# Shorter path through the last routing batch: own PSUM banks and four feature-major slots, with the pad writes gathered on one queue and the block table overlaid in BIG

A Trainium2 kernel in raw Bass, reviewed for correctness before it was run.

## The reference

~~~python
import numpy as np
import jax
import jax.numpy as jnp
def _softmax(x, axis=-1):
    return jax.nn.softmax(x, axis=axis)
def _gelu(x):
    return jax.nn.gelu(x, approximate=True)
def _silu(x):
    return jax.nn.silu(x)
def _sigmoid(x):
    return jax.nn.sigmoid(x)
def _layernorm(x, axis=-1, eps=1e-05):
    m = jnp.mean(x, axis=axis, keepdims=True)
    v = jnp.var(x, axis=axis, keepdims=True)
    return (x - m) / jnp.sqrt(v + eps)
def _scatter_add(tgt, idx, src, axis=0):
    return tgt.at[idx].add(src)
def _segment_sum(src, seg, n):
    return jax.ops.segment_sum(src, seg, n)
kernel_name = 'mk_xattn_ffn_d1_seqx_r8_43a415'
def setup_inputs(seed: int=0):
    np.random.seed(seed)
    _w = jnp.asarray
    def _rec_inputs():
        import jax
        import jax.numpy as jnp
        _rk = jax.random.key(seed)
        x = -0.0002928 + 1 * jax.random.normal(jax.random.fold_in(_rk, 1), (128, 64, 128), jnp.float32)
        _lenS = 64 - jax.random.randint(jax.random.fold_in(_rk, 7), (128,), 0, max(1, 64 // 4) + 1, jnp.int32)
        _lenS2 = 64 - jax.random.randint(jax.random.fold_in(_rk, 8), (128,), 0, max(1, 64 // 4) + 1, jnp.int32)
        _ctx_1024P = jax.random.normal(jax.random.fold_in(_rk, 11), (128, 16, 128), jnp.float32)
        _ctx_1024c = jax.random.dirichlet(jax.random.fold_in(_rk, 511), 0.3 * jnp.ones((16,), jnp.float32), (128, 64))
        _ctx_1024t = jnp.einsum('bsk,bkd->bsd', _ctx_1024c, _ctx_1024P)
        _ctx_1024t = _ctx_1024t * jax.lax.rsqrt(jnp.mean(jnp.square(_ctx_1024t)) + 1e-12) * 0.953939
        ctx_1024 = -1.39393e-06 + 0.999914 * (_ctx_1024t + 0.3 * jax.random.normal(jax.random.fold_in(_rk, 611), (128, 64, 128), jnp.float32))
        return (x, ctx_1024)
    x, ctx_1024 = _rec_inputs()
    def _L0_xattn_setup():
        import jax, jax.numpy as jnp
        import numpy as np
        D_MODEL = 128
        NUM_HEADS = 16
        D_K = D_MODEL // NUM_HEADS
        def _split_heads(x, B, S):
            return x.reshape(B, S, NUM_HEADS, D_K).transpose(0, 2, 1, 3)
        key = jax.random.key(seed)
        ks = jax.random.split(key, 12)
        B, S, D = (2, 256, D_MODEL)
        s = 1.0 / np.sqrt(D)
        inp = {'Q': jax.random.normal(ks[0], (B, S, D), jnp.float32), 'K': jax.random.normal(ks[1], (B, S, D), jnp.float32), 'V': jax.random.normal(ks[2], (B, S, D), jnp.float32), 'Wq': jax.random.normal(ks[3], (D, D), jnp.float32) * s, 'bq': jax.random.normal(ks[4], (D,), jnp.float32) * s, 'Wk': jax.random.normal(ks[5], (D, D), jnp.float32) * s, 'bk': jax.random.normal(ks[6], (D,), jnp.float32) * s, 'Wv': jax.random.normal(ks[7], (D, D), jnp.float32) * s, 'bv': jax.random.normal(ks[8], (D,), jnp.float32) * s, 'Wo': jax.random.normal(ks[9], (D, D), jnp.float32) * s, 'bo': jax.random.normal(ks[10], (D,), jnp.float32) * s}
        return inp
    _L0_xattn_all = _L0_xattn_setup()
    _L0_xattn_in = {k: v for k, v in _L0_xattn_all.items() if k in ('Wq', 'bq', 'Wk', 'bk', 'Wv', 'bv', 'Wo', 'bo')}
    del _L0_xattn_all
    def _L0_ffn_setup():
        import jax, jax.numpy as jnp
        import numpy as np
        D_MODEL, D_FF, N_EXP = (128, 512, 8)
        key = jax.random.key(seed)
        ks = jax.random.split(key, 8)
        s = lambda fan_in: 1.0 / np.sqrt(fan_in)
        x = jax.random.normal(ks[0], (4, 256, D_MODEL), dtype=jnp.float32)
        Wr = jax.random.uniform(ks[1], (N_EXP, D_MODEL), jnp.float32, -s(D_MODEL), s(D_MODEL))
        br = jax.random.uniform(ks[2], (N_EXP,), jnp.float32, -s(D_MODEL), s(D_MODEL))
        W1 = jax.random.uniform(ks[3], (N_EXP, D_FF, D_MODEL), jnp.float32, -s(D_MODEL), s(D_MODEL))
        b1 = jax.random.uniform(ks[4], (N_EXP, D_FF), jnp.float32, -s(D_MODEL), s(D_MODEL))
        W2 = jax.random.uniform(ks[5], (N_EXP, D_MODEL, D_FF), jnp.float32, -s(D_FF), s(D_FF))
        b2 = jax.random.uniform(ks[6], (N_EXP, D_MODEL), jnp.float32, -s(D_FF), s(D_FF))
        return {'x': x, 'Wr': Wr, 'br': br, 'W1': W1, 'b1': b1, 'W2': W2, 'b2': b2}
    _L0_ffn_all = _L0_ffn_setup()
    _L0_ffn_in = {k: v for k, v in _L0_ffn_all.items() if k in ('Wr', 'br', 'W1', 'b1', 'W2', 'b2')}
    del _L0_ffn_all
    return {'x': x, 'ctx_1024': ctx_1024, 'L0_xattn_Wq': _L0_xattn_in['Wq'], 'L0_xattn_bq': _L0_xattn_in['bq'], 'L0_xattn_Wk': _L0_xattn_in['Wk'], 'L0_xattn_bk': _L0_xattn_in['bk'], 'L0_xattn_Wv': _L0_xattn_in['Wv'], 'L0_xattn_bv': _L0_xattn_in['bv'], 'L0_xattn_Wo': _L0_xattn_in['Wo'], 'L0_xattn_bo': _L0_xattn_in['bo'], 'L0_ffn_Wr': _L0_ffn_in['Wr'], 'L0_ffn_br': _L0_ffn_in['br'], 'L0_ffn_W1': _L0_ffn_in['W1'], 'L0_ffn_b1': _L0_ffn_in['b1'], 'L0_ffn_W2': _L0_ffn_in['W2'], 'L0_ffn_b2': _L0_ffn_in['b2']}
def reference(x, ctx_1024, L0_xattn_Wq, L0_xattn_bq, L0_xattn_Wk, L0_xattn_bk, L0_xattn_Wv, L0_xattn_bv, L0_xattn_Wo, L0_xattn_bo, L0_ffn_Wr, L0_ffn_br, L0_ffn_W1, L0_ffn_b1, L0_ffn_W2, L0_ffn_b2):
    import jax
    import jax.numpy as jnp
    def _L0_xattn_ref(Q, K, V, Wq, bq, Wk, bk, Wv, bv, Wo, bo):
        import jax, jax.numpy as jnp
        import numpy as np
        D_MODEL = 128
        NUM_HEADS = 16
        D_K = D_MODEL // NUM_HEADS
        def _split_heads(x, B, S):
            return x.reshape(B, S, NUM_HEADS, D_K).transpose(0, 2, 1, 3)
        B, S, D = Q.shape
        q = _split_heads(Q @ Wq.T + bq, B, S)
        k = _split_heads(K @ Wk.T + bk, B, S)
        v = _split_heads(V @ Wv.T + bv, B, S)
        scale = 1.0 / np.sqrt(D_K).astype(np.float32)
        scores = jnp.einsum('bhqd,bhkd->bhqk', q, k) * scale
        probs = jax.nn.softmax(scores, axis=-1)
        out = jnp.einsum('bhqk,bhkd->bhqd', probs, v)
        out = out.transpose(0, 2, 1, 3).reshape(B, S, D)
        return out @ Wo.T + bo
    def _L0_ffn_ref(x, Wr, br, W1, b1, W2, b2):
        import jax, jax.numpy as jnp
        import numpy as np
        D_MODEL, D_FF, N_EXP = (128, 512, 8)
        B, S, D = x.shape
        xf = x.reshape(-1, D)
        logits = xf @ Wr.T + br
        expert_idx = jnp.argmax(logits, axis=-1)
        h = jax.nn.relu(jnp.einsum('td,efd->etf', xf, W1) + b1[:, None, :])
        y = jnp.einsum('etf,edf->etd', h, W2) + b2[:, None, :]
        out = y[expert_idx, jnp.arange(xf.shape[0])]
        return out.reshape(B, S, D)
    x = x + _L0_xattn_ref(_layernorm(x, axis=-1), ctx_1024, ctx_1024, L0_xattn_Wq, L0_xattn_bq, L0_xattn_Wk, L0_xattn_bk, L0_xattn_Wv, L0_xattn_bv, L0_xattn_Wo, L0_xattn_bo)
    x = x + _L0_ffn_ref(_layernorm(x, axis=-1), L0_ffn_Wr, L0_ffn_br, L0_ffn_W1, L0_ffn_b1, L0_ffn_W2, L0_ffn_b2)
    return x
_drawn_inputs = setup_inputs
def setup_inputs(seed=0):
    import zlib
    import numpy as np
    out = dict(_drawn_inputs(seed))
    spreads = {}
    factors = {'L0_xattn_bk': 8.0, 'L0_ffn_b1': 3.258}
    for name, (base, spread) in spreads.items():
        noise = np.random.default_rng([zlib.crc32(name.encode()), seed]).standard_normal(out[name].shape)
        drawn = base * np.exp(spread * noise) if base else spread * noise
        out[name] = jnp.asarray(drawn.astype(out[name].dtype))
    for name, factor in factors.items():
        out[name] = (out[name] * factor).astype(out[name].dtype)
    return out
~~~

## The kernel before

This version passed the check below.

Parts that the change does not touch are left out, as marked.

~~~python
import concourse.bass as bass
from concourse import mybir
from contextlib import ExitStack
import numpy as np
P = 128
D = 128
SEQ = 64
BATCH = 128
TOK = BATCH * SEQ
NT = TOK // P
GT = 4
NG = NT // GT
GW = GT * P
H = 16
DK = D // H
HP = H // 2
E = 8
F = 512
FC = F // P
CAP = TOK + P
NB = TOK // P + E - 1
PADS = NB - TOK // P
ROWS = E * CAP + PADS * P
KR = 4
ST = 8
NS = NT // ST
RR = 8
ID, MU, RS = D, D + 1, D + 2
RW = D + 4
WEW = F + FC + D
EPS = 1e-5
SCALE = float(1.0 / np.sqrt(np.float32(DK)))
# ... lines 33 to 58 left out
M_BN = 4
M_MOM = 11
M_INV = (15, 16)
M_SEED = 12
M_CEN = 13
M_TR = 15
M_LG = 16
M_TOP = 21
M_HOT = 22
M_RANK = 22
M_POS = 23
INV_STEPS = 12
M_XR = 24
M_OUT = M_XR + 3
RK = 2 * P + ST * E
STEPS = NT - ST + M_OUT + ST
class Step:
# ... lines 76 to 81 left out
    def turn(self, k):
        return self.it * (self.ring // k) + self.r // k + 1
    def batch(self, m):
        if self.r != m % ST:
            return None
        j = self.it - m // ST if m >= ST else self.it
        return None if isinstance(j, int) and not 0 <= j < NS else j
def need(eng, sem, value):
    if not isinstance(value, int) or value > 0:
        eng.wait_ge(sem, value)
def steps(eng, first, last, ring, body, peel=0, tail=0):
# ... lines 93 to 96 left out
    if hi - lo > 1:
        with eng.Fori(lo, hi) as it:
            for r in range(ring):
                body(Step(it, r, ring))
    else:
        hi = lo
    for n in range(hi * ring, last):
        body(Step(n // ring, n % ring, ring))
def build(nc, x, ctxT, wts, we, w2, con, pad, ids, out):
    f32, i32 = mybir.dt.float32, mybir.dt.int32
    ALU, ACT, AX = mybir.AluOpType, mybir.ActivationFunctionType, mybir.AxisListType
    x_v = x.rearrange("(t p) d -> p t d", p=P)
    rows = nc.dram_tensor("rows", (ROWS, RW), f32).ap()
    ctx = ExitStack()
    with ctx:
        def sb(name, *shape, dt=f32):
            return ctx.enter_context(nc.sbuf_tensor(name, list(shape), dt))
        def sem(name):
            return ctx.enter_context(nc.semaphore(name))
        def sems(name, n):
            return [sem(f"{name}{i}") for i in range(n)]
        X = sb("X", P, NT, RW)
        BIG = sb("BIG", P, 3 * TOK)
        QT = BIG[:, 0:TOK]
        KT = BIG[:, TOK:2 * TOK]
        V = BIG[:, 2 * TOK:3 * TOK]
        C = sb("C", P, C_END)
        ident, tri, ones = C[:, C_ID:C_ID + P], C[:, C_TRI:C_TRI + P], C[:, C_ONE:C_ONE + P]
        W = sb("W", P, W_END)
        WQ, WK, WV, WO, BV = (W[:, a:a + D] for a in (W_Q, W_K, W_V, W_O, W_BV))
        BO = W[:, W_BO:W_BO + D]
        BQK = W[:, W_BQ:W_BQ + 2]
        WR, BR = W[:, W_R:W_R + E], W[:, W_BR:W_BR + E]
        XC = sb("XC", P, ST, D)
        X1T = sb("X1T", P, 2, 2, P)
        STAT2, MS2 = sb("STAT2", P, ST, 6), sb("MS2", P, 4, ST)
        MINUS, HALF, VAR2, Y, YY = sb("MINUS", P, ST), sb("HALF", P, ST), sb("VAR2", P, ST), sb("Y", P, ST), sb("YY", P, ST)
        LG, PREF = sb("LG", P, ST, E), sb("PREF", P, ST, E)
        TOP = sb("TOP", P, ST)
        HOT = sb("HOT", P, ST + 1, E)
        XR = sb("XR", P, 4, RW)
        BASE = sb("BASE", P, E)
        POS = sb("POS", P, ST + 1, E)
        DEST = sb("DEST", P, ST)
        STAT = sb("STAT", P, GT, 6)
        MS = sb("MS", P, 4, GT)
        MV = sb("MV", P, 2, 2, GT)
        SD = sb("SD", P, 2, GT)
        RSTD = sb("RSTD", P, GT)
        QS = sb("QS", P, KR, P)
        KJ = sb("KJ", P, 2, 2, 4, SEQ)
        KM = sb("KM", P, KR, 2, H, SEQ)
        SB = sb("SB", P, 2, H * SEQ)
        MX = sb("MX", P, 2, H)
        PT = sb("PT", P, 2, HP, P)
        XN = SB[:].rearrange("p r (t d) -> p (r t) d", d=D)[:, 0:2 * GT, :].rearrange("p (r t) d -> p r t d", r=2)
        XNT = SB[:, 1, :].rearrange("p (r w) -> p r w", r=2)
        CT = PT[:].rearrange("p r (k a) d -> p (r k) (a d)", k=2)
        VP = sb("VP", P, 2, 2, HP, 32)
        RD = sb("RD", P, P)
        OT = sb("OT", P, 2, P)
        def big(at, *shape):
            n = int(np.prod(shape))
            v = BIG[:, at:at + n]
            if len(shape) == 2:
                v = v.rearrange("p (a b) -> p a b", a=shape[0])
            if len(shape) == 3:
                v = v.rearrange("p (a b c) -> p a b c", a=shape[0], b=shape[1])
            return v, at + n
        at = 0
        PADR, at = big(at, RW)
        CMP, at = big(at, NB * E)
        TE, at = big(at, 6, E)
        TB, at = big(at, 4, NB)
        WE, at = big(at, E, WEW)
        RT, at = big(at, RR, RW)
        RN, at = big(at, 4, P)
        XT, at = big(at, 2, P)
        km = KM[:].rearrange("p r b h k -> p (r b h k)")
        W2 = km[:, 0:E * F].rearrange("p (e c d) -> p e c d", e=E, c=FC)
        WS = km[:, E * F:E * F + 4 * WEW].rearrange("p (r f) -> p r f", r=4)
        HT = SB[:, 0, :].rearrange("p (r f) -> p r f", r=2)
        YO = SB[:, 1, :].rearrange("p (r d) -> p r d", r=RR)
        assert at <= 3 * TOK
        IDS = sb("IDS", P, NT, dt=i32)
        DESTI = sb("DESTI", P, ST, dt=i32)
        TABI = sb("TABI", 1, 2, NB, dt=i32)
        CNTI = sb("CNTI", 1, E, dt=i32)
        PS = ctx.enter_context(nc.psum_tensor("PS", [P, 8 * 512], f32))
        def bank(k, n=1):
            return PS[:, 512 * k:512 * (k + n)]
        con_in, w_in, ids_in, w2_in = sem("con_in"), sem("w_in"), sem("ids_in"), sem("w2_in")
        x_in, ct_in = sems("x_in", 4), sems("ct_in", 4)
        stat_done, mv_done, sd_done, rstd_done, xn_done = (sem(n) for n in ("stat_done", "mv_done", "sd_done", "rstd_done", "xn_done"))
        xt_done, xnt_ready = sem("xt_done"), sem("xnt_ready")
        q_done, k_done, v_done = sem("q_done"), sem("k_done"), sem("v_done")
        q_kept, k_kept, v_kept = sem("q_kept"), sem("k_kept"), sem("v_kept")
        bo_mm, bo_ready, xb_done = sem("bo_mm"), sem("bo_ready"), sem("xb_done")
        zeroed = sem("zeroed")
        qs_in, km_in = sems("qs_in", KR), sems("km_in", KR)
        kj_done, vp_done = sem("kj_done"), sem("vp_done")
        s_done, mx_done, sub_done, exp_done = (sem(n) for n in ("s_done", "mx_done", "sub_done", "exp_done"))
        pt_done, pt_ready, od_done, rd_done, ot_ready = (sem(n) for n in ("pt_done", "pt_ready", "od_done", "rd_done", "ot_ready"))
        wo_done, x1_done = sem("wo_done"), sem("x1_done")
        half_done, gap_done, half2, gap2 = (sem(n) for n in ("half_done", "gap_done", "half2", "gap2"))
        stat2, mv2, inv_step, xc_done, scaled = (sem(n) for n in ("stat2", "mv2", "inv_step", "xc_done", "scaled"))
        seed_step = sem("seed_step")
        id_done, xt2_done, x1t_ready = (sem(n) for n in ("id_done", "xt2_done", "x1t_ready"))
        lgp_done, lg_ready, top_done, eq_done, pref_done, best_done, hot_done = (
            sem(n) for n in ("lgp_done", "lg_ready", "top_done", "eq_done", "pref_done", "best_done", "hot_done"))
        rank_done, zero_row, pos_done, posm_done, dest_done, desti_done = (
            sem(n) for n in ("rank_done", "zero_row", "pos_done", "posm_done", "dest_done", "desti_done"))
        base_carry = sem("base_carry")
        routed, sent, xr_ready = sems("routed", 4), sem("sent"), sem("xr_ready")
        padr_in, pads_out, pad_out = sem("padr_in"), sem("pads_out"), sem("pad_out")
        cnt_ready, tab_step, tab_ready = sem("cnt_ready"), sem("tab_step"), sem("tab_ready")
        rt_in, ws_ready, y_out = sems("rt_in", RR), sem("ws_ready"), sems("y_out", RR)
        we_in, rn_done = sem("we_in"), sem("rn_done")
        bx_done, bxt_ready, h_done, hb_done, h_ready = (sem(n) for n in ("bx_done", "bxt_ready", "h_done", "hb_done", "h_ready"))
        y_done, yx_done, yo_ready = sem("y_done"), sem("yx_done"), sem("yo_ready")
        block = ctx.enter_context(nc.Block())
        @block.sync
        def _(sp):
            def load_group(s):
                def go(before):
                    if before:
                        sp.wait_ge(stat_done, s.n - 3)
                    sp.dma_start(X[:, bass.ds(s.n * GT, GT), 0:D], x_v[:, bass.ds(s.n * GT, GT), :]).then_inc(x_in[s.r], 16)
                    if isinstance(s.n, int) and s.n == 0:
                        sp.dma_start(C[:], con).then_inc(con_in, 16)
                        sp.dma_start(W[:], wts).then_inc(w_in, 16)
                        sp.dma_start(IDS[:], ids).then_inc(ids_in, 16)
                    if before:
                        sp.wait_ge(v_done, s.n - 3)
                        sp.wait_ge(k_done, s.n - 3)
                    sp.dma_start(CT[:, s.r, :], ctxT[:, bass.ds(s.n * GW, GW)]).then_inc(ct_in[s.r], 16)
                go(not isinstance(s.n, int) or s.n >= 4)
            steps(sp, 0, NG, 4, load_group, peel=4)
            sp.wait_ge(zeroed, 2)
            sp.wait_ge(q_kept, 1)
            def spread(s):
                need(sp, s_done, s.n - KR + 1)
                sp.dma_start(QS[:, s.r, :], QT[:, bass.ds(s.n * P, P)]).then_inc(qs_in[s.r], 16)
                sp.wait_ge(kj_done, s.n + 1)
                for g in range(4):
                    r = slice(32 * g, 32 * g + 32)
                    sp.dma_start(KM[r, s.r, :, 4 * g:4 * g + 4, :], KJ[r, s.r % 2]).then_inc(km_in[s.r], 16)
            for n in range(KR):
                spread(Step(0, n, KR))
            sp.wait_ge(q_kept, NG)
            steps(sp, KR, NT, KR, spread, peel=4)
            sp.wait_ge(s_done, NT)
            sp.dma_start(W2, w2).then_inc(w2_in, 16)
            sp.wait_ge(vp_done, NT)
            for r in range(KR):
                sp.wait_ge(qs_in[r], 16 * (NT // KR))
            sp.dma_start(PADR[:], pad).then_inc(padr_in, 16)
            sp.dma_start(WE[:], we).then_inc(we_in, 16)
            sp.wait_ge(padr_in, 16)
            for k in range(PADS):
                sp.dma_start(rows[E * CAP + k * P:E * CAP + (k + 1) * P, :], PADR[:]).then_inc(pads_out, 16)
            sp.wait_ge(cnt_ready, 1)
            for e in range(E // 2):
                end = sp.value_load(CNTI[0:1, e:e + 1], min_val=0, max_val=ROWS - P)
                sp.dma_start(rows[bass.ds(end, P), :], PADR[:]).then_inc(pads_out, 16)
            sp.wait_ge(tab_ready, 1)
            sp.wait_ge(pads_out, 16 * (PADS + E))
            for q in range(4):
                sp.wait_ge(routed[q], 16 * NT // 4)
            def load_block(s):
                whole = not isinstance(s.n, int)
                if whole or s.n < NB:
                    row = sp.value_load(TABI[0:1, 0, bass.ds(s.n, 1)], min_val=0, max_val=ROWS - P)
                    need(sp, y_out[s.r], 16 * s.it)
                    sp.dma_start(RT[:, s.r, :], rows[bass.ds(row, P), :]).then_inc(rt_in[s.r], 16)
            steps(sp, 0, NB, RR, load_block, peel=RR)
        @block.gpsimd
        def _(pool):
            nc.gpsimd.memset(KM[:], 0.0).then_inc(zeroed, 1)
            nc.gpsimd.memset(VP[:], 0.0).then_inc(zeroed, 1)
            pool.wait_ge(ids_in, 16)
            nc.gpsimd.tensor_copy(X[:, :, ID:ID + 1].bitcast(i32), IDS[:].unsqueeze(2)).then_inc(id_done, 1)
            nc.gpsimd.memset(X[:, :, RS + 1:RW], 0.0).then_inc(id_done, 1)
            pool.wait_ge(bo_ready, 1)
            def add_bias(s):
                pool.wait_ge(xn_done, s.n + 1)
                g = X[:, bass.ds(s.n * GT, GT), 0:D]
                nc.gpsimd.tensor_tensor(g, g, BO.unsqueeze(1).to_broadcast([P, GT, D]), ALU.add).then_inc(xb_done, 1)
            jmask = C[:, C_JM:C_JM + 4 * SEQ].rearrange("p (j k) -> p j k", j=4)
            def copies(s):
                whole = not isinstance(s.n, int)
                b2 = s.back(2)
                if whole or b2.n >= 0:
                    pool.wait_ge(km_in[b2.r % KR], 64 * b2.turn(KR))
                for b in range(2):
                    k = KT[:, bass.ds(s.n * P + SEQ * b, SEQ)].unsqueeze(1).to_broadcast([P, 4, SEQ])
                    last = nc.gpsimd.tensor_tensor(KJ[:, s.r % 2, b], k, jmask, ALU.mult)
                last.then_inc(kj_done, 1)
# ... lines 295 to 302 left out
            pool.wait_ge(id_done, 2)
            last_row, last_token = pool.to_reg(ROWS - 1), pool.to_reg(TOK - 1)
            def newton(j, first, last):
                ops = []
                for turn in range(INV_STEPS // 4):
                    end = Y[:] if turn < INV_STEPS // 4 - 1 else X[:, bass.ds(j * ST, ST), RS]
                    ops += [lambda: nc.gpsimd.tensor_tensor(YY[:], Y[:], Y[:], ALU.mult),
                            lambda: nc.gpsimd.tensor_tensor(YY[:], YY[:], HALF[:], ALU.mult),
                            lambda: nc.gpsimd.tensor_tensor(YY[:], C[:, C_1H:C_1H + ST], YY[:], ALU.subtract),
                            lambda dst=end: nc.gpsimd.tensor_tensor(dst, YY[:], Y[:], ALU.mult)]
                for k in range(first, last):
                    ops[k]().then_inc(inv_step, 1)
                    pool.wait_ge(inv_step, INV_STEPS * j + k + 1)
            def masks(s):
                whole = not isinstance(s.n, int)
                if whole or KR <= s.n < NT:
                    copies(s)
# ... lines 320 to 344 left out
                for t in range(ST):
                    j = s.batch(M_OUT + t)
                    if j is not None:
                        pool.wait_ge(xr_ready, j * ST + t + 1)
                        pool.sem_inc(sent, 1)
                        nc.gpsimd.indirect_dma_start(
                            out=rows, out_offset=bass.IndirectOffsetOnAxis(ap=DESTI[:, t:t + 1], axis=0),
                            in_=XR[:, t % 4, :], in_offset=None,
                            bounds_check=last_row, oob_is_err=False).then_inc(routed[t % 4], 16)
            steps(pool, 0, STEPS, ST, masks, peel=32, tail=STEPS - NT)
            def home(s):
                pool.wait_ge(yo_ready, s.n + 1)
                pool.sem_inc(sent, 1)
                nc.gpsimd.indirect_dma_start(
                    out=out, out_offset=bass.IndirectOffsetOnAxis(ap=RT[:, s.r, ID:ID + 1].bitcast(i32), axis=0),
                    in_=YO[:, s.r, :], in_offset=None, bounds_check=last_token, oob_is_err=False).then_inc(y_out[s.r], 16)
            steps(pool, 0, NB, RR, home)
            for r in range(RR):
                pool.wait_ge(y_out[r], 16 * len(range(r, NB, RR)))
        @block.scalar
        def _(act):
# ... lines 366 to 371 left out
            def keep(t):
                whole = not isinstance(t.n, int)
                if whole or t.n < NG:
                    root(t.n, SD[:, t.r, :], MV[:, t.r, 1, :], 2, mv_done, sd_done, rstd_done)
                if not whole and t.n < 1:
                    return
                s = t.back(1)
                act.wait_ge(xt_done, s.n + 1)
                need(act, q_done, s.n - 1)
                nc.scalar.copy(XNT[:, s.r, :], bank(s.r)).then_inc(xnt_ready, 1)
                act.wait_ge(k_done, s.n + 1)
                nc.scalar.activation(KT[:, bass.ds(s.n * GW, GW)], bank(4 + s.r), ACT.Identity, bias=BQK[:, 1:2]).then_inc(k_kept, 1)
                act.wait_ge(q_done, s.n + 1)
                nc.scalar.activation(QT[:, bass.ds(s.n * GW, GW)], bank(2 + s.r), ACT.Identity, bias=BQK[:, 0:1]).then_inc(q_kept, 1)
            steps(act, 0, NG + 1, 2, keep, peel=4, tail=1)
            def softmax(s):
                whole = not isinstance(s.n, int)
                for i in range(4):
                    j = s.batch(M_CEN + i)
                    if j is not None:
                        act.wait_ge(mv2, j + 1)
                        need(act, xt2_done, 4 * j - 3 + i)
                        for t in (2 * i, 2 * i + 1):
                            last = nc.scalar.activation(XC[:, t, :], X[:, bass.ds(j * ST + t, 1), 0:D].rearrange("p a d -> p (a d)"),
                                                        ACT.Identity, bias=MINUS[:, t:t + 1])
                        last.then_inc(xc_done, 1)
                for i in range(4):
                    j = s.batch(M_TR + 1 + i)
                    if j is not None:
                        act.wait_ge(xt2_done, 4 * j + i + 1)
                        need(act, lgp_done, 4 * j + i - 1)
                        nc.scalar.copy(X1T[:, i % 2].rearrange("p t d -> p (t d)"), bank(7)[:, 0:2 * P]).then_inc(x1t_ready, 1)
                for t in range(ST):
                    j = s.batch(M_XR + t)
                    if j is not None:
                        turn = 2 * j + t // 4
                        need(act, routed[t % 4], 16 * turn)
                        act.wait_ge(inv_step, INV_STEPS * (j + 1))
                        nc.scalar.copy(XR[:, t % 4, :], X[:, bass.ds(j * ST + t, 1), :].rearrange("p a w -> p (a w)")).then_inc(xr_ready, 1)
                if whole or s.n < NT:
                    act.wait_ge(sub_done, s.n + 1)
                    nc.scalar.activation(SB[:, s.r % 2, :], SB[:, s.r % 2, :], ACT.Exp, scale=SCALE).then_inc(exp_done, 1)
                if whole or 1 <= s.n < NT + 1:
                    b = s.back(1)
                    act.wait_ge(pt_done, b.n + 1)
                    need(act, od_done, b.n - 1)
                    nc.scalar.copy(PT[:, b.r % 2].rearrange("p a b -> p (a b)"), bank(4, 2)).then_inc(pt_ready, 1)
            steps(act, 0, STEPS, ST, softmax, peel=32, tail=STEPS - NT)
            act.wait_ge(padr_in, 16)
            act.wait_ge(cnt_ready, 1)
            for e in range(E // 2, E):
                end = act.value_load(CNTI[0:1, e:e + 1], min_val=0, max_val=ROWS - P)
                act.dma_start(rows[bass.ds(end, P), :], PADR[:]).then_inc(pads_out, 16)
            act.wait_ge(we_in, 16)
            act.wait_ge(tab_ready, 1)
            def ffn(s):
                whole = not isinstance(s.n, int)
                if whole or 1 <= s.n < NB + 1:
                    b = s.back(1)
                    act.wait_ge(bx_done, b.n + 1)
                    need(act, h_done, b.n - 1)
                    nc.scalar.copy(XT[:, b.r % 2, :], bank(b.r % 2)[:, 0:P]).then_inc(bxt_ready, 1)
                if whole or s.n < NB:
                    need(act, h_done, s.n - 3)
                    need(act, yx_done, s.n - 3)
                    ex = act.value_load(TABI[0:1, 1, bass.ds(s.n, 1)], min_val=0, max_val=E - 1)
                    nc.scalar.copy(WS[:, s.r % 4, :], WE[:, bass.ds(ex, 1), :].rearrange("p e f -> p (e f)")).then_inc(ws_ready, 1)
                if whole or s.n >= 2:
                    b = s.back(2)
                    act.wait_ge(hb_done, b.n + 1)
                    nc.scalar.activation(HT[:, b.r % 2, :], HT[:, b.r % 2, :], ACT.Relu).then_inc(h_ready, 1)
            steps(act, 0, NB + 2, RR, ffn, peel=RR, tail=2)
        @block.vector
        def _(dve):
            def moments(n, st, ms, mean, minus, var, half, gap, mv, var_read):
# ... lines 447 to 453 left out
                nc.vector.tensor_scalar(mean, ms[:, 0, :], 0.5, None, ALU.mult)
                if minus is not None:
                    nc.vector.tensor_scalar(minus, ms[:, 0, :], -0.5, None, ALU.mult)
                nc.vector.scalar_tensor_tensor(ms[:, 3, :], ms[:, 2, :], 0.25, ms[:, 2, :], ALU.mult, ALU.mult).then_inc(gap, 1)
# ... lines 458 to 464 left out
            def normalise(dst, src, mean, inv):
                return nc.vector.tensor_scalar(dst, src, mean, inv, ALU.subtract, ALU.mult)
            def stage1(s):
                whole = not isinstance(s.n, int)
                if whole or s.n < NG:
                    dve.wait_ge(x_in[s.r], 16 * (s.it + 1))
                    xg = X[:, bass.ds(s.n * GT, GT), 0:D]
# ... lines 472 to 493 left out
                dve.wait_ge(v_done, b.n + 1)
                nc.vector.tensor_copy(V[:, bass.ds(b.n * GW, GW)], bank(6 + b.r % 2)).then_inc(v_kept, 1)
            steps(dve, 0, NG + 2, 4, stage1, peel=4, tail=2)
            nc.vector.memset(HOT[:, ST, :], 0.0).then_inc(zero_row, 1)
            nc.vector.tensor_copy(BASE[:], C[:, C_BASE:C_BASE + E]).then_inc(base_carry, 1)
            def stage3_early(s):
                j = s.batch(M_TOP)
                if j is not None:
                    need(dve, dest_done, j)
                    need(dve, hot_done, j)
                    dve.wait_ge(lgp_done, 4 * j + 4)
                    dve.wait_ge(inv_step, INV_STEPS * (j + 1))
                    nc.vector.tensor_tensor(PREF[:], bank(7)[:, 2 * P:2 * P + ST * E].rearrange("p (t e) -> p t e", e=E),
                                            X[:, bass.ds(j * ST, ST), RS:RS + 1].to_broadcast([P, ST, E]), ALU.mult).then_inc(scaled, 1)
                    dve.wait_ge(scaled, j + 1)
                    nc.vector.tensor_tensor(LG[:], PREF[:], BR.unsqueeze(1).to_broadcast([P, ST, E]), ALU.add).then_inc(lg_ready, 1)
# ... lines 510 to 524 left out
                if j is not None:
# ... lines 526 to 529 left out
                    nc.vector.tensor_tensor(POS[:], bank(7)[:, RK:RK + (ST + 1) * E].rearrange("p (t e) -> p t e", e=E),
                                            BASE[:].unsqueeze(1).to_broadcast([P, ST + 1, E]), ALU.add).then_inc(pos_done, 1)
                    dve.wait_ge(pos_done, j + 1)
                    nc.vector.tensor_copy(BASE[:], POS[:, ST, :]).then_inc(base_carry, 1)
                    nc.vector.tensor_tensor(LG[:], POS[:, 0:ST, :], HOT[:, 0:ST, :], ALU.mult).then_inc(posm_done, 1)
# ... lines 535 to 537 left out
            def stage2(s):
# ... lines 539 to 545 left out
                if whole or s.n < NT:
# ... lines 547 to 552 left out
                    nc.vector.tensor_tensor(SB[:, s.r % 2].rearrange("p (h k) -> p h k", h=H), sc,
                                            MX[:, s.r % 2, :].unsqueeze(2).to_broadcast([P, H, SEQ]), ALU.subtract).then_inc(sub_done, 1)
                if whole or 2 <= s.n < NT + 2:
                    b = s.back(2)
# ... lines 557 to 592 left out
            dve.wait_ge(vp_done, NT)
            dve.wait_ge(base_carry, NS + 1)
            nc.vector.tensor_copy(CNTI[:], BASE[0:1, :]).then_inc(cnt_ready, 1)
            made = [0]
            def link(ins):
# ... lines 598 to 622 left out
            link(nc.vector.tensor_scalar(TB[0:1, 2, :], TB[0:1, 0, :], float(E - 1), None, ALU.min))
            nc.vector.tensor_copy(TABI[:, 1, :], TB[0:1, 2, :]).then_inc(tab_ready, 1)
            def ffn(s):
                whole = not isinstance(s.n, int)
# ... lines 627 to 631 left out
                if whole or 2 <= s.n < NB + 2:
# ... lines 633 to 635 left out
                    nc.vector.tensor_tensor(HT[:, b.r % 2, :].rearrange("p (c t) -> p c t", c=FC),
                                            bank(2 + b.r % 2).rearrange("p (c t) -> p c t", c=FC),
                                            WS[:, b.r % 4, F:F + FC].unsqueeze(2).to_broadcast([P, FC, P]),
                                            ALU.add).then_inc(hb_done, 1)
                if whole or s.n >= 3:
                    b = s.back(3)
                    need(dve, y_out[b.r], 16 * b.it)
# ... lines 643 to 646 left out
                    nc.vector.tensor_tensor(YO[:, b.r, :], YO[:, b.r, :], RT[:, b.r, 0:D], ALU.add).then_inc(yo_ready, 1)
            steps(dve, 0, NB + 3, RR, ffn, peel=RR, tail=3)
        @block.tensor
        def _(pe):
            pe.wait_ge(con_in, 16)
            pe.wait_ge(w_in, 16)
            nc.tensor.matmul(bank(7)[:, 0:D], BV, WO, start=True, stop=True).then_inc(bo_mm, 1)
            def stage1(s):
                whole = not isinstance(s.n, int)
                pe.wait_ge(xn_done, s.n + 1)
                need(pe, xnt_ready, s.n - 1)
                for t in range(GT):
                    last = nc.tensor.transpose(bank(s.r % 2)[:, t * P:(t + 1) * P], XN[:, s.r % 2, t, :], ident)
                last.then_inc(xt_done, 1)
                pe.wait_ge(ct_in[s.r], 16 * (s.it + 1))
                need(pe, k_kept, s.n - 1)
                nc.tensor.matmul(bank(4 + s.r % 2), WK, CT[:, s.r, :], start=True, stop=True).then_inc(k_done, 1)
                need(pe, v_kept, s.n - 1)
                if isinstance(s.n, int) and s.n == 1:
                    pe.wait_ge(bo_ready, 1)
                for b in range(2 * GT):
                    for r in range(2):
                        h = slice(SEQ * r, SEQ * r + SEQ)
                        last = nc.tensor.matmul(bank(6 + s.r % 2)[h, b * SEQ:(b + 1) * SEQ], CT[:, s.r, b * SEQ:(b + 1) * SEQ],
                                                WV[:, h], start=True, stop=True)
                last.then_inc(v_done, 1)
                pe.wait_ge(xnt_ready, s.n + 1)
                need(pe, q_kept, s.n - 1)
                nc.tensor.matmul(bank(2 + s.r % 2), WQ, XNT[:, s.r % 2, :], start=True, stop=True).then_inc(q_done, 1)
            steps(pe, 0, NG, 4, stage1, peel=4)
            pe.wait_ge(q_kept, NG)
            pe.wait_ge(v_kept, NG)
            ob = C[:, C_OB:C_OB + 64].rearrange("p (s m) -> p s m", s=2)
            def project(b):
                pe.wait_ge(ot_ready, b.n + 1)
                nc.tensor.matmul(bank(6)[:, 0:128], OT[:, b.r % 2, :], WO, start=True, stop=True).then_inc(wo_done, 1)
            def stage2(s):
                whole = not isinstance(s.n, int)
                if whole or s.n < NT:
                    pe.wait_ge(qs_in[s.r % KR], 16 * s.turn(KR))
                    pe.wait_ge(km_in[s.r % KR], 64 * s.turn(KR))
                    need(pe, sub_done, s.n - 1)
                    for half in range(2):
                        for b in range(2):
                            if half and b and (whole or s.n >= 3):
                                project(s.back(3))
                            q = QS[:, s.r % KR, SEQ * b:SEQ * b + SEQ]
                            k = KM[:, s.r % KR, b, 8 * half:8 * half + 8, :]
                            last = nc.tensor.matmul(bank(2 * (s.r % 2) + half)[SEQ * b:SEQ * b + SEQ, :], q, k, start=True, stop=True)
                    last.then_inc(s_done, 1)
                elif s.n < NT + 3:
                    project(s.back(3))
                if whole or 1 <= s.n < NT + 1:
                    b1 = s.back(1)
                    pe.wait_ge(exp_done, b1.n + 1)
                    need(pe, pt_ready, b1.n)
                    for hp in range(HP):
                        last = nc.tensor.transpose(bank(4, 2)[:, hp * P:(hp + 1) * P], SB[:, b1.r % 2, hp * P:(hp + 1) * P], ident)
                    last.then_inc(pt_done, 1)
                if whole or 2 <= s.n < NT + 2:
                    b2 = s.back(2)
                    pe.wait_ge(pt_ready, b2.n + 1)
                    pe.wait_ge(vp_done, b2.n + 1)
                    need(pe, x1_done, b2.n)
                    for b in range(2):
                        for z in range(2):
                            for c in range(4):
                                nc.tensor.matmul(bank(6)[32 * c:32 * c + 32, SEQ * b:SEQ * b + SEQ],
                                                 VP[:, b2.r % 2, b, 2 * c + z, :], PT[:, b2.r % 2, 2 * c + z, SEQ * b:SEQ * b + SEQ],
                                                 start=z == 0, stop=z == 1)
                    for z in range(2):
                        for c in range(4):
                            last = nc.tensor.matmul(bank(6)[32 * c:32 * c + 32, P:2 * P], ob[:, z, :],
                                                    PT[:, b2.r % 2, 2 * c + z, :], start=z == 0, stop=z == 1)
                    last.then_inc(od_done, 1)
                for i in range(4):
                    j = s.batch(M_LG + i)
                    if j is not None:
                        pe.wait_ge(x1t_ready, 4 * j + i + 1)
                        for t in range(2):
                            at = 2 * P + (2 * i + t) * E
                            last = nc.tensor.matmul(bank(7)[:, at:at + E], X1T[:, i % 2, t, :], WR, start=True, stop=True)
                        last.then_inc(lgp_done, 1)
                for i in range(4):
                    j = s.batch(M_TR + i)
                    if j is not None:
                        pe.wait_ge(xc_done, 4 * j + i + 1)
                        need(pe, x1t_ready, 4 * j + i)
                        if i == 0:
                            need(pe, pos_done, j)
                        for t in range(2):
                            last = nc.tensor.transpose(bank(7)[:, t * P:(t + 1) * P], XC[:, 2 * i + t, :], ident)
                        last.then_inc(xt2_done, 1)
                j = s.batch(M_RANK)
                if j is not None:
                    pe.wait_ge(hot_done, j + 1)
                    sums = bank(7)[:, RK:RK + (ST + 1) * E]
                    nc.tensor.matmul(sums, tri, HOT[:].rearrange("p t e -> p (t e)"), start=True, stop=False)
                    for t in range(ST):
                        last = nc.tensor.matmul(sums[:, (t + 1) * E:].rearrange("p (t e) -> p t e", e=E), ones,
                                                HOT[:, t:t + 1, :].to_broadcast([P, ST - t, E]), start=False, stop=t == ST - 1)
                    last.then_inc(rank_done, 1)
            pe.wait_ge(zero_row, 1)
            steps(pe, 0, STEPS, ST, stage2, peel=24, tail=STEPS - NT)
            pe.wait_ge(sub_done, NT)
            pe.wait_ge(pt_ready, NT)
            pe.wait_ge(w2_in, 16)
            pe.wait_ge(tab_ready, 1)
            def transpose_rows(s):
                whole = not isinstance(s.n, int)
                pe.wait_ge(rn_done, s.n + 1)
                need(pe, bxt_ready, s.n - 1)
                nc.tensor.transpose(bank(s.r % 2)[:, 0:P], RN[:, s.r % 4, :], ident).then_inc(bx_done, 1)
            def ffn(s):
                whole = not isinstance(s.n, int)
                if whole or s.n >= 2:
                    ex = pe.value_load(TABI[0:1, 1, bass.ds(s.back(2).n, 1)], min_val=0, max_val=E - 1)
                if whole or s.n < NB:
                    transpose_rows(s)
                if whole or 1 <= s.n < NB + 1:
                    b = s.back(1)
                    pe.wait_ge(bxt_ready, b.n + 1)
                    pe.wait_ge(ws_ready, b.n + 1)
                    need(pe, hb_done, b.n - 1)
                    for c in range(FC):
                        last = nc.tensor.matmul(bank(2 + b.r % 2)[:, c * P:(c + 1) * P], WS[:, b.r % 4, c * P:(c + 1) * P],
                                                XT[:, b.r % 2, :], start=True, stop=True)
                    last.then_inc(h_done, 1)
                if whole or s.n >= 2:
                    b = s.back(2)
                    pe.wait_ge(h_ready, b.n + 1)
                    need(pe, yx_done, b.n - 1)
                    for c in range(FC):
                        w = W2[:, bass.ds(ex, 1), c, :].rearrange("p a d -> p (a d)")
                        last = nc.tensor.matmul(bank(4 + b.r % 2)[:, 0:D], HT[:, b.r % 2, c * P:(c + 1) * P], w,
                                                start=c == 0, stop=c == FC - 1)
                    last.then_inc(y_done, 1)
            steps(pe, 0, NB + 2, RR, ffn, peel=RR, tail=2)
def kernel(x, ctx_1024, L0_xattn_Wq, L0_xattn_bq, L0_xattn_Wk, L0_xattn_bk, L0_xattn_Wv, L0_xattn_bv,
           L0_xattn_Wo, L0_xattn_bo, L0_ffn_Wr, L0_ffn_br, L0_ffn_W1, L0_ffn_b1, L0_ffn_W2, L0_ffn_b2):
# ... lines 787 to 807 left out
    args = [nc.dram_tensor("in_" + k, a.shape, mybir.dt.from_np(a.dtype), kind="ExternalInput").ap()
            for k, a in arrays.items()]
    out = nc.dram_tensor("out", (TOK, D), mybir.dt.float32, kind="ExternalOutput").ap()
# ... lines 811 to 814 left out
~~~

## The change

The change shortens the serial tail between attention and the expert FFN. For the last routing batch, the four transpose pairs go to PSUM banks 0 to 3, which the scores no longer need, so they can be issued together instead of taking turns on bank 7. `X1T` grows to four slots to match. All pad rows are now written from the sync queue, the wait for the scattered rows moves to just before the first row load, and the block table `TABI` moves into the dead `QT` part of `BIG` to make room.

~~~diff
--- before.py
+++ after.py
@@ -127,9 +127,9 @@
         BO = W[:, W_BO:W_BO + D]
         BQK = W[:, W_BQ:W_BQ + 2]
         WR, BR = W[:, W_R:W_R + E], W[:, W_BR:W_BR + E]
         XC = sb("XC", P, ST, D)
-        X1T = sb("X1T", P, 2, 2, P)
+        X1T = sb("X1T", P, 4, 2, P)
         STAT2, MS2 = sb("STAT2", P, ST, 6), sb("MS2", P, 4, ST)
         MINUS, HALF, VAR2, Y, YY = sb("MINUS", P, ST), sb("HALF", P, ST), sb("VAR2", P, ST), sb("Y", P, ST), sb("YY", P, ST)
         LG, PREF = sb("LG", P, ST, E), sb("PREF", P, ST, E)
         TOP = sb("TOP", P, ST)
@@ -167,8 +167,10 @@
         PADR, at = big(at, RW)
         CMP, at = big(at, NB * E)
         TE, at = big(at, 6, E)
         TB, at = big(at, 4, NB)
+        TABI, at = big(at, 2, NB)
+        TABI = TABI[0:1].bitcast(i32)
         WE, at = big(at, E, WEW)
         RT, at = big(at, RR, RW)
         RN, at = big(at, 4, P)
         XT, at = big(at, 2, P)
@@ -179,9 +181,8 @@
         YO = SB[:, 1, :].rearrange("p (r d) -> p r d", r=RR)
         assert at <= 3 * TOK
         IDS = sb("IDS", P, NT, dt=i32)
         DESTI = sb("DESTI", P, ST, dt=i32)
-        TABI = sb("TABI", 1, 2, NB, dt=i32)
         CNTI = sb("CNTI", 1, E, dt=i32)
         PS = ctx.enter_context(nc.psum_tensor("PS", [P, 8 * 512], f32))
         def bank(k, n=1):
             return PS[:, 512 * k:512 * (k + n)]
@@ -213,8 +214,10 @@
         rt_in, ws_ready, y_out = sems("rt_in", RR), sem("ws_ready"), sems("y_out", RR)
         we_in, rn_done = sem("we_in"), sem("rn_done")
         bx_done, bxt_ready, h_done, hb_done, h_ready = (sem(n) for n in ("bx_done", "bxt_ready", "h_done", "hb_done", "h_ready"))
         y_done, yx_done, yo_ready = sem("y_done"), sem("yx_done"), sem("yo_ready")
+        def tr_bank(j, i):
+            return i if isinstance(j, int) and j == NS - 1 else 7
         block = ctx.enter_context(nc.Block())
         @block.sync
         def _(sp):
             def load_group(s):
@@ -255,19 +258,20 @@
             sp.wait_ge(padr_in, 16)
             for k in range(PADS):
                 sp.dma_start(rows[E * CAP + k * P:E * CAP + (k + 1) * P, :], PADR[:]).then_inc(pads_out, 16)
             sp.wait_ge(cnt_ready, 1)
-            for e in range(E // 2):
+            for e in range(E):
                 end = sp.value_load(CNTI[0:1, e:e + 1], min_val=0, max_val=ROWS - P)
                 sp.dma_start(rows[bass.ds(end, P), :], PADR[:]).then_inc(pads_out, 16)
             sp.wait_ge(tab_ready, 1)
             sp.wait_ge(pads_out, 16 * (PADS + E))
-            for q in range(4):
-                sp.wait_ge(routed[q], 16 * NT // 4)
             def load_block(s):
                 whole = not isinstance(s.n, int)
                 if whole or s.n < NB:
                     row = sp.value_load(TABI[0:1, 0, bass.ds(s.n, 1)], min_val=0, max_val=ROWS - P)
+                    if isinstance(s.n, int) and s.n == 0:
+                        for q in range(4):
+                            sp.wait_ge(routed[q], 16 * NT // 4)
                     need(sp, y_out[s.r], 16 * s.it)
                     sp.dma_start(RT[:, s.r, :], rows[bass.ds(row, P), :]).then_inc(rt_in[s.r], 16)
             steps(sp, 0, NB, RR, load_block, peel=RR)
         @block.gpsimd
@@ -398,10 +402,10 @@
                 for i in range(4):
                     j = s.batch(M_TR + 1 + i)
                     if j is not None:
                         act.wait_ge(xt2_done, 4 * j + i + 1)
-                        need(act, lgp_done, 4 * j + i - 1)
-                        nc.scalar.copy(X1T[:, i % 2].rearrange("p t d -> p (t d)"), bank(7)[:, 0:2 * P]).then_inc(x1t_ready, 1)
+                        need(act, lgp_done, 4 * j - 3 + i)
+                        nc.scalar.copy(X1T[:, i].rearrange("p t d -> p (t d)"), bank(tr_bank(j, i))[:, 0:2 * P]).then_inc(x1t_ready, 1)
                 for t in range(ST):
                     j = s.batch(M_XR + t)
                     if j is not None:
                         turn = 2 * j + t // 4
@@ -416,13 +420,8 @@
                     act.wait_ge(pt_done, b.n + 1)
                     need(act, od_done, b.n - 1)
                     nc.scalar.copy(PT[:, b.r % 2].rearrange("p a b -> p (a b)"), bank(4, 2)).then_inc(pt_ready, 1)
             steps(act, 0, STEPS, ST, softmax, peel=32, tail=STEPS - NT)
-            act.wait_ge(padr_in, 16)
-            act.wait_ge(cnt_ready, 1)
-            for e in range(E // 2, E):
-                end = act.value_load(CNTI[0:1, e:e + 1], min_val=0, max_val=ROWS - P)
-                act.dma_start(rows[bass.ds(end, P), :], PADR[:]).then_inc(pads_out, 16)
             act.wait_ge(we_in, 16)
             act.wait_ge(tab_ready, 1)
             def ffn(s):
                 whole = not isinstance(s.n, int)
@@ -676,8 +675,13 @@
             steps(pe, 0, NG, 4, stage1, peel=4)
             pe.wait_ge(q_kept, NG)
             pe.wait_ge(v_kept, NG)
             ob = C[:, C_OB:C_OB + 64].rearrange("p (s m) -> p s m", s=2)
+            def feature_major(j, i):
+                pe.wait_ge(xc_done, 4 * j + i + 1)
+                for t in range(2):
+                    last = nc.tensor.transpose(bank(tr_bank(j, i))[:, t * P:(t + 1) * P], XC[:, 2 * i + t, :], ident)
+                last.then_inc(xt2_done, 1)
             def project(b):
                 pe.wait_ge(ot_ready, b.n + 1)
                 nc.tensor.matmul(bank(6)[:, 0:128], OT[:, b.r % 2, :], WO, start=True, stop=True).then_inc(wo_done, 1)
             def stage2(s):
@@ -722,22 +726,27 @@
                 for i in range(4):
                     j = s.batch(M_LG + i)
                     if j is not None:
                         pe.wait_ge(x1t_ready, 4 * j + i + 1)
+                        if i == 0:
+                            need(pe, pos_done, j)
                         for t in range(2):
                             at = 2 * P + (2 * i + t) * E
-                            last = nc.tensor.matmul(bank(7)[:, at:at + E], X1T[:, i % 2, t, :], WR, start=True, stop=True)
+                            last = nc.tensor.matmul(bank(7)[:, at:at + E], X1T[:, i, t, :], WR, start=True, stop=True)
                         last.then_inc(lgp_done, 1)
                 for i in range(4):
                     j = s.batch(M_TR + i)
-                    if j is not None:
-                        pe.wait_ge(xc_done, 4 * j + i + 1)
-                        need(pe, x1t_ready, 4 * j + i)
-                        if i == 0:
-                            need(pe, pos_done, j)
-                        for t in range(2):
-                            last = nc.tensor.transpose(bank(7)[:, t * P:(t + 1) * P], XC[:, 2 * i + t, :], ident)
-                        last.then_inc(xt2_done, 1)
+                    if j is None or (isinstance(j, int) and j == NS - 1):
+                        continue
+                    need(pe, x1t_ready, 4 * j + i)
+                    if i == 0:
+                        need(pe, pos_done, j)
+                    feature_major(j, i)
+                j = s.batch(M_TR)
+                if isinstance(j, int) and j == NS - 1:
+                    pe.wait_ge(sub_done, NT)
+                    for i in range(4):
+                        feature_major(j, i)
                 j = s.batch(M_RANK)
                 if j is not None:
                     pe.wait_ge(hot_done, j + 1)
                     sums = bank(7)[:, RK:RK + (ST + 1) * E]
~~~

## The check

The check is the build for the chip, then a run in the instruction-level simulator with its race detector on. The run must end, and the outputs must be finite and agree with the reference within bounds. The ways it can end:

A. it passes
B. a data race: two accesses to the same memory (SBUF, PSUM or DRAM) that nothing orders, a PSUM bank conflict among them
C. a semaphore race: a wait that different increments can meet, or an increment or clear that is not ordered with a wait and can change what the wait sees
D. deadlock or hang: instructions wait on each other for ever, whether the build finds the cycle, the simulator stops, or the run times out
E. NaN or inf turns up in an output or on the way
F. wrong values: finite, but they differ from the reference by more than the check allows
G. a read of memory that was never written or still holds another tile's data, or an access out of bounds
H. the build refuses the kernel: no space, an operand or instruction that the hardware rules do not allow, or a check of the builder such as low-precision accumulation
I. the chip stops the program with an error

## The review, before the run

**Last batch, banks 0 to 3.** With NS=8, batch 7's `M_TR` step is n=71. The loop covers n=24..63 on PE and 32..63 on ACT, assuming the elided `steps` honours `tail=STEPS - NT`. Inside the loop the symbolic `it - 1` reaches only 6, so j=7 is always a Python int. PE and ACT therefore pick the same bank from `tr_bank`. Steps 72 to 74 skip i=1..3 through `continue`, so each transpose pair is issued once and `xt2_done` still ends at 32.

The earlier users of banks 0 to 3 are the score matmuls, read by DVE for the max and the subtraction. `pe.wait_ge(sub_done, NT)` covers both reads. The next writer is the FFN on the same PE queue. It comes after the batch-7 logits, which wait for `x1t_ready` 32, so ACT has finished reading.

**Bank 7.** The last batch drops the `pos_done` wait before its transposes, since they no longer touch bank 7. Its logits do, and the new `need(pe, pos_done, j)` at i=0 makes them wait for DVE's read of batch 6's ranks. ACT does not read bank 7 for j=7.

For j<7 the turns are unchanged. Each logits matmul waits for `x1t_ready` 4j+i+1, and each transpose needs `x1t_ready` 4j+i. PE and ACT never meet in the bank. The rank group still runs unbroken after `hot_done`.

**X1T reuse.** Slot i of batch j-1 is read by logits number 4(j-1)+i+1 = 4j-3+i. That is exactly the value in `need(act, lgp_done, 4 * j - 3 + i)`. Batch 0 gives values ≤ 0 and skips the wait.

**Deadlock.** PE at n=71 waits for `xc_done` up to 32, which ACT signals at the head of its step 72, before its first `xt2_done` 29 wait there.
- ACT's step 71 also waits for `routed[3]` ≥ 176. That is batch 5's scatter at Pool step 70, fed by ranks from PE step 62.
- `pos_done` 7 at PE step 72 needs batch 6's rank from PE step 70.
- No visible wait closes a cycle.

**TABI overlay.** Offsets in floats: PADR 132, CMP to 700, TE to 748, TB to 1032, TABI to 1174, WE to 6326, RT to 7382, RN to 7894, XT to 8150. This stays below 8192, so everything is still inside `QT`.

`QT` is last read by the `QS` loads. PE waits for `qs_in` before `s_done`, and DVE depends on that before it builds the tables. CMP, TE and TB already rely on this order. SP, ACT and PE all wait for `tab_ready` before reading. The bitcast keeps the element size and the [1, 2, NB] shape.

**Pads.** SP issues 7+8=15 writes, and the wait is 16·15. Regions `end..end+127` fit within CAP = TOK+128. ACT no longer reads `PADR`, so its dropped waits protect nothing. `tab_ready` follows `cnt_ready` in DVE order.

The `routed` waits now sit in the peeled n=0 step, after a value load that reads only `TABI`, and still before any load from `rows`. Later loads follow on the same queue.

**Numerics and initialisation.** The arithmetic is the same. Each `bank(i)[:, 0:2 * P]` is filled by two 128-column transposes before the copy.

**Least trusted: SBUF space.** `X1T` gains 2048 bytes per partition, and removing `TABI` returns 568. Summing the visible allocations, with only the visible constants counted in `C` (720 floats), gives about 211.7 kB. The Trainium skill's SBUF page gives roughly 208 KiB usable, 212,992 bytes. That leaves about 1.2 kB for constants whose offsets are elided and for padding. Two 71-entry block-index vectors would take 568 bytes and fit. Four extra value loads on SP are a minor register concern, as each value is used immediately.

Chances: A 0.79, B 0.05, C 0.02, D 0.03, E 0.01, F 0.02, G 0.01, H 0.06, I 0.01.

Forecast: A

## The result

The version passed the check.

## An earlier try

An earlier version of this change failed with a data race:

~~~text
PsumBankConflict: PSUM bank conflict (core 0): PE WRITE(PS) and the earlier DVE READ(PS) both use PSUM bank 7, partitions 0-31, and nothing orders them: the earlier instruction is DVE instruction #805 and engine PE is only synchronized with DVE instructions through #804. Two engines may not access one 2048-byte PSUM bank within the same 32-partition quadrant at the same time, reads included and whether or not their bytes overlap (here partitions 0-127 on DVE and 0-127 on PE): the bank is one single-ported RAM per partition and the hardware does not arbitrate. On trn2 the NEFF runs to completion and NRT reports TRAINIUM_NC_ERROR_TYPE_PSUM_COLLISION (NRT_EXEC_COMPLETED_WITH_ERR, code 1004), a colliding read can return corrupted data and a colliding Activation or DVE write is mostly dropped; measured for every pairing of a PE write, an Activation read or write and a DVE read or write in one block, clean across quadrants and across banks. Order the two with a semaphore wait, or put them on different banks. (neuron-cc's scheduler fences such pairs, in a pass concourse does not run; Tile serializes the accesses to each PSUM bank.)
[cut]
~~~

From that version to this one:

~~~diff
--- before.py
+++ after.py
@@ -721,18 +721,20 @@
                     for z in range(2):
                         for c in range(4):
                             last = nc.tensor.matmul(bank(6)[32 * c:32 * c + 32, P:2 * P], ob[:, z, :],
                                                     PT[:, b2.r % 2, 2 * c + z, :], start=z == 0, stop=z == 1)
                     last.then_inc(od_done, 1)
                 for i in range(4):
                     j = s.batch(M_LG + i)
                     if j is not None:
                         pe.wait_ge(x1t_ready, 4 * j + i + 1)
+                        if i == 0:
+                            need(pe, pos_done, j)
                         for t in range(2):
                             at = 2 * P + (2 * i + t) * E
                             last = nc.tensor.matmul(bank(7)[:, at:at + E], X1T[:, i, t, :], WR, start=True, stop=True)
                         last.then_inc(lgp_done, 1)
                 for i in range(4):
                     j = s.batch(M_TR + i)
                     if j is None or (isinstance(j, int) and j == NS - 1):
                         continue
                     need(pe, x1t_ready, 4 * j + i)
~~~

## Which parts matter

Each of these was run through the same check:

- the change without its part at lines 270 to 403 (from `need(sp, y_out[s.r], 16 * s.it)`) of the kernel before: read memory that it had not written, or went out of bounds ("RuntimeError: Attempt to read data for sbuf tensor X1T (id: 11) accessed memory that's uninitialized")
- the change without its part at lines 726 to 739 (from `for t in range(2):`) of the kernel before: gave wrong values ("output 0 (128, 64, 128): relative error 2.070e-01 (under 2e-2 is asked for); farthest at (11, 7, 4): -1.6061961650848389 for -0.02994459867477417")

## Why

**Bank 7 before the last logits.** This is the place that an earlier try decides. The old code put `need(pe, pos_done, j)` in front of the bank-7 transposes of every batch, and the logits, later on the same PE queue, inherited it.

For batch 7 the transposes leave bank 7, so that wait goes with them. Counting with `batch`:

- batch 6's rank matmuls fall in PE step 8·6+22 = 70;
- batch 7's transposes begin in step 8·7+15 = 71;
- batch 7's first logits fall in step 72.

Nothing else in front of the logits covers DVE's `POS` add, which reads batch 6's rank sums. `x1t_ready` comes from ACT, whose copy does not wait for that add.

The earlier try lacked the wait and was refused: "PE WRITE(PS) and the earlier DVE READ(PS) both use PSUM bank 7". The only difference to the passing version is `if i == 0:` with `need(pe, pos_done, j)` before the logits. The `POS` add itself increments `pos_done`. For batches 1 to 6 the transposes already wait for the same value, so the added line matters for batch 7.

**X1T slots on both engines.** ACT writes `X1T[:, i]` and PE reads `X1T[:, i, t, :]`. The two left-out runs show that the sides must change together.

- Without the part at lines 270 to 403, ACT still fills only slots 0 and 1, and the simulator stops on uninitialised `X1T`.
- Without the part at lines 726 to 739, PE reads `i % 2` and keeps all its transposes on bank 7. The run ends with relative error 2.070e-01. The worst element, (11, 7, 4), is token 711 if rows are flattened in order: tile 5, so i=2, t=1. There PE reads slot 0, which holds tile 1 of that batch. For batch 7, ACT would also copy banks 0 to 3, where PE had put no transposes.

Reuse of a slot is held by `need(act, lgp_done, 4 * j - 3 + i)`. That is the count reached when the previous batch's logits i are done. Keeping two slots with this looser wait would, in batch 7, where all four transposes come before the first logits, let ACT overwrite a slot before PE read it (not run).

**Banks 0 to 3.** The scores of tiles 62 and 63 are the last data there. `pe.wait_ge(sub_done, NT)` orders the new transposes behind DVE's reads. A chain already did so: PE waits for `exp_done` 64 in step 64, and ACT gives it only after `sub_done` 64. Afterwards the FFN writes these banks on the same PE queue, behind `x1t_ready` 32, so ACT's copies are done.

**Progress.** PE in step 71 waits for `xc_done` up to 32. ACT makes the last of these in step 72 (`M_CEN + 3` = 16), in the loop that stands before its `xt2_done` wait. The run ended, so no cycle exists.

**Pads, rows and TABI.** SP now makes 7+8 = 15 pad writes against `16 * (PADS + E)` = 240. The `routed` waits stand in the peeled trip 0, before the first load from `rows`. The overlaid `TABI` lies in BIG below 8192 floats, in the dead `QT` part. The build accepted the SBUF total.

**Not settled.** No run isolates the `sub_done` wait, the `TABI` overlay or the moved `routed` waits. The first left-out part also drops the `routed` waits, but it stops at `X1T` first. The second puts the old `pos_done` wait back, so it says nothing about the added one.

## On a chip

No run shown was on a chip. The Trainium skill's "PSUM — Partial Sum Buffer" says that the hardware does not arbitrate a bank conflict, so the bank-7 order rests on the semaphore alone, and the simulator's detector accepts it. Whether the shorter tail saves time, and how close on-chip activation tables keep near-tied expert choices to the reference, is left open by everything shown.

## The review in hindsight

The review was right, and the deciding step is in its paragraph on bank 7: the last batch "drops the `pos_done` wait before its transposes", but its logits still use the bank, and "the new `need(pe, pos_done, j)` at i=0 makes them wait for DVE's read of batch 6's ranks". The earlier try differs by exactly that wait and failed with a conflict in that bank.

The X1T check, matching 4(j-1)+i+1 to the ACT wait, is also sound, and the left-out runs confirm that both sides must move together.

One weakness is the ranking of risk. SBUF space was named as least trusted and H got 0.06 against 0.05 for B. The earlier try shows that a real hazard of this change lay in the wait that left bank 7 with the transposes. The review closed that place, but did not say that the single added line carries the whole order for batch 7.

## What to carry to other kernels

When work moves off a shared PSUM bank, look at the waits that move away with it: a later instruction on the same engine may have been ordered only through them. Go through the remaining accesses to the old bank, last trip included, and find a wait for each engine that still reads or writes it. When a ring of slots grows, change the index on the writing and the reading engine together and rework the reuse count for the new depth.
